# Attention stage: PSUM banks regrouped into a three-bank score ring and a two-slot ring shared by the row-maximum scores and the transposes

A Trainium2 kernel in raw Bass, reviewed for correctness before it was run.

## The reference

~~~python
import numpy as np
import jax
import jax.numpy as jnp
def _softmax(x, axis=-1):
    return jax.nn.softmax(x, axis=axis)
def _gelu(x):
    return jax.nn.gelu(x, approximate=True)
def _silu(x):
    return jax.nn.silu(x)
def _sigmoid(x):
    return jax.nn.sigmoid(x)
def _layernorm(x, axis=-1, eps=1e-05):
    m = jnp.mean(x, axis=axis, keepdims=True)
    v = jnp.var(x, axis=axis, keepdims=True)
    return (x - m) / jnp.sqrt(v + eps)
def _scatter_add(tgt, idx, src, axis=0):
    return tgt.at[idx].add(src)
def _segment_sum(src, seg, n):
    return jax.ops.segment_sum(src, seg, n)
kernel_name = 'mk_recurrent_d1_jaxref_r4_e95467'
def setup_inputs(seed: int=0):
    np.random.seed(seed)
    _w = jnp.asarray
    def _L0_attn_setup():
        import jax, jax.numpy as jnp
        import numpy as np
        NUM_HEADS = 16
        GROUP_SIZE = 4
        DIM = 256
        HEAD_DIM = DIM // NUM_HEADS
        NUM_GROUPS = max(1, NUM_HEADS // GROUP_SIZE)
        SCALE = HEAD_DIM ** (-0.5)
        key = jax.random.key(seed)
        k1, k2, k3, k4, k5 = jax.random.split(key, 5)
        B, T = (1, 1024)
        x = jax.random.normal(k1, (B, T, DIM), dtype=jnp.float32)
        Wq = jax.random.normal(k2, (DIM, NUM_HEADS * HEAD_DIM), dtype=jnp.float32) * DIM ** (-0.5)
        Wk = jax.random.normal(k3, (DIM, NUM_GROUPS * HEAD_DIM), dtype=jnp.float32) * DIM ** (-0.5)
        Wv = jax.random.normal(k4, (DIM, NUM_GROUPS * HEAD_DIM), dtype=jnp.float32) * DIM ** (-0.5)
        Wo = jax.random.normal(k5, (NUM_HEADS * HEAD_DIM, DIM), dtype=jnp.float32) * DIM ** (-0.5)
        return {'x': x, 'Wq': Wq, 'Wk': Wk, 'Wv': Wv, 'Wo': Wo}
    _L0_attn_in = _L0_attn_setup()
    def _L0_ffn_setup():
        import jax, jax.numpy as jnp
        import numpy as np
        DIM = 256
        HIDDEN = 768
        SCALE = 1.0 / 127.0
        def _dequant(w_int, dtype):
            return w_int.astype(dtype) * jnp.asarray(SCALE, dtype)
        key = jax.random.key(seed)
        k_x, k_g, k_u, k_d = jax.random.split(key, 4)
        x = jax.random.normal(k_x, (4, 512, DIM), dtype=jnp.float32)
        w_gate = jax.random.randint(k_g, (HIDDEN, DIM), -127, 128, dtype=jnp.int32)
        w_up = jax.random.randint(k_u, (HIDDEN, DIM), -127, 128, dtype=jnp.int32)
        w_down = jax.random.randint(k_d, (DIM, HIDDEN), -127, 128, dtype=jnp.int32)
        return {'x': x, 'w_gate': w_gate, 'w_up': w_up, 'w_down': w_down}
    _L0_ffn_in = _L0_ffn_setup()
    _d = {'L0_attn_x': _L0_attn_in['x'], 'L0_attn_Wq': _L0_attn_in['Wq'], 'L0_attn_Wk': _L0_attn_in['Wk'], 'L0_attn_Wv': _L0_attn_in['Wv'], 'L0_attn_Wo': _L0_attn_in['Wo'], 'L0_ffn_w_gate': _L0_ffn_in['w_gate'], 'L0_ffn_w_up': _L0_ffn_in['w_up'], 'L0_ffn_w_down': _L0_ffn_in['w_down']}
    _x0 = _d['L0_attn_x']
    _d['L0_attn_x'] = jax.random.normal(jax.random.fold_in(jax.random.key(seed), 1), (16, 1024, 256), dtype=_x0.dtype)
    del _x0
    return _d
def reference(L0_attn_x, L0_attn_Wq, L0_attn_Wk, L0_attn_Wv, L0_attn_Wo, L0_ffn_w_gate, L0_ffn_w_up, L0_ffn_w_down):
    def _L0_attn_ref(x, Wq, Wk, Wv, Wo):
        import jax, jax.numpy as jnp
        import numpy as np
        NUM_HEADS = 16
        GROUP_SIZE = 4
        DIM = 256
        HEAD_DIM = DIM // NUM_HEADS
        NUM_GROUPS = max(1, NUM_HEADS // GROUP_SIZE)
        SCALE = HEAD_DIM ** (-0.5)
        B, T, C = x.shape
        rep = NUM_HEADS // NUM_GROUPS
        q = (x @ Wq).reshape(B, T, NUM_HEADS, HEAD_DIM)
        k = (x @ Wk).reshape(B, T, NUM_GROUPS, HEAD_DIM)
        v = (x @ Wv).reshape(B, T, NUM_GROUPS, HEAD_DIM)
        k = jnp.repeat(k, rep, axis=2)
        v = jnp.repeat(v, rep, axis=2)
        scores = jnp.einsum('bqhd,bkhd->bhqk', q, k) * SCALE
        weights = jax.nn.softmax(scores, axis=-1)
        out = jnp.einsum('bhqk,bkhd->bqhd', weights, v)
        out = out.reshape(B, T, NUM_HEADS * HEAD_DIM)
        return out @ Wo
    def _L0_ffn_ref(x, w_gate, w_up, w_down):
        import jax, jax.numpy as jnp
        import numpy as np
        DIM = 256
        HIDDEN = 768
        SCALE = 1.0 / 127.0
        def _dequant(w_int, dtype):
            return w_int.astype(dtype) * jnp.asarray(SCALE, dtype)
        wg = _dequant(w_gate, x.dtype)
        wu = _dequant(w_up, x.dtype)
        wd = _dequant(w_down, x.dtype)
        gate = jnp.einsum('bsd,hd->bsh', x, wg)
        up = jnp.einsum('bsd,hd->bsh', x, wu)
        h = jax.nn.silu(gate) * up
        return jnp.einsum('bsh,dh->bsd', h, wd)
    x = L0_attn_x
    xn = _layernorm(x, axis=-1)
    s = _L0_attn_ref(xn, L0_attn_Wq, L0_attn_Wk, L0_attn_Wv, L0_attn_Wo)
    g = _silu(_L0_ffn_ref(xn, L0_ffn_w_gate, L0_ffn_w_up, L0_ffn_w_down))
    x = x + s * g
    return x
_drawn_inputs = setup_inputs
def setup_inputs(seed=0):
    import zlib
    import numpy as np
    out = dict(_drawn_inputs(seed))
    spreads = {}
    factors = {}
    for name, (base, spread) in spreads.items():
        noise = np.random.default_rng([zlib.crc32(name.encode()), seed]).standard_normal(out[name].shape)
        drawn = base * np.exp(spread * noise) if base else spread * noise
        out[name] = jnp.asarray(drawn.astype(out[name].dtype))
    for name, factor in factors.items():
        out[name] = (out[name] * factor).astype(out[name].dtype)
    return out
~~~

## The kernel before

This version passed the check below.

~~~python
from contextlib import ExitStack
import concourse.bass as bass
from concourse import mybir
ALU = mybir.AluOpType
ACT = mybir.ActivationFunctionType
AX = mybir.AxisListType
F32 = mybir.dt.float32
BF16 = mybir.dt.bfloat16
I32 = mybir.dt.int32
P = 128
BANK = 512
HEADS, GROUPS, HEAD_DIM = 16, 4, 16
PER_GROUP = HEADS // GROUPS
EPS = 1e-5
WEIGHT_SCALE = 1.0 / 127.0
SCORE_SCALE = HEAD_DIM ** -0.5
TERMS = [(0, 0), (0, 1), (0, 2), (1, 0), (1, 1), (2, 0)]
STACK = len(TERMS) * HEAD_DIM
ROWS = STACK + 3
def project(nc, psum, ident, x, w_q, w_k, w_v, w_gate_t, w_up_t, w_down_t, q_parts, k_parts, v_out, gate_out):
    tokens, dim = x.shape
    hidden = w_gate_t.shape[1]
    T = BANK // P
    CHUNKS = tokens // BANK
    KD = dim // P
    KH = hidden // P
    KV = GROUPS * HEAD_DIM
    assert KD == 2 and CHUNKS % 2 == 0 and T * KV <= BANK
    x_v = x.rearrange("(c t p) d -> c p t d", t=T, p=P)
    gate_v = gate_out.rearrange("(c t p) d -> c p t d", t=T, p=P)
    v_v = v_out.rearrange("(c t p) d -> c p t d", t=T, p=P)
    q_v = q_parts.rearrange("a (r p) (c n) -> c r p a n", p=P, n=BANK)
    k_v = k_parts.rearrange("a p (c n) -> c p a n", n=BANK)
    with ExitStack() as ctx:
        def sb(name, shape, dt=F32):
            return ctx.enter_context(nc.sbuf_tensor(name, shape, dt))
        def sem(name):
            return ctx.enter_context(nc.semaphore(name))
        wq = sb("wq", [P, KD, dim])
        wk = sb("wk", [P, KD, KV])
        wv = sb("wv", [P, KD, KV])
        w_int = sb("w_int", [P, 3, KD * hidden], I32)
        wg = sb("wg", [P, KD, hidden])
        wu = sb("wu", [P, KD, hidden])
        wd = sb("wd", [P, KH, dim])
        x_t = sb("x_t", [P, 2, T, dim])
        stats = sb("stats", [P, T, 6])
        moments = sb("moments", [P, T, 2])
        var_eps = sb("var_eps", [P, T])
        minus_half = sb("minus_half", [P, T])
        eps = sb("eps", [P, T])
        pause = sb("pause", [P, 1])
        rstd = sb("rstd", [P, T])
        xn = sb("xn", [P, T, dim])
        xn_t = sb("xn_t", [P, 2, KD, BANK])
        parts = sb("parts", [P, 3, 3, BANK], BF16)
        rest = sb("rest", [P, 3, BANK])
        v_t = sb("v_t", [P, T, KV])
        silu_gate = sb("silu_gate", [P, 2, BANK])
        h_t = sb("h_t", [P, 2, KH, BANK])
        gate_t = sb("gate_t", [P, T, dim])
        weights_in = sem("weights_in")
        weights_ready = sem("weights_ready")
        consts_ready = sem("consts_ready")
        x_in = [sem("x_in_even"), sem("x_in_odd")]
        stats_chain = sem("stats_chain")
        stats_done = sem("stats_done")
        var_done = sem("var_done")
        rstd_done = sem("rstd_done")
        xn_done = sem("xn_done")
        turned = sem("turned")
        xn_t_done = sem("xn_t_done")
        proj_done = sem("proj_done")
        high_done = sem("high_done")
        rest_done = sem("rest_done")
        mid_done = sem("mid_done")
        low_done = sem("low_done")
        v_done = sem("v_done")
        gate_up_done = sem("gate_up_done")
        silu_done = sem("silu_done")
        h_done = sem("h_done")
        down_done = sem("down_done")
        gate_done = sem("gate_done")
        qk_stored = sem("qk_stored")
        v_stored = sem("v_stored")
        gate_stored = sem("gate_stored")
        QK_STORES = 3 * 16
        turned0, xn0, xn_t0, v0, gate0, gate_up0, h0, rest0, low0, down0 = 1, 2, 1, 1, 2, KH * 2, 2, 1, 1, 1
        stored0 = 16
        block = ctx.enter_context(nc.Block())
        @block.sync
        def _(sp):
            sp.dma_start(wq[:], w_q.rearrange("(k p) n -> p k n", p=P)).then_inc(weights_in, 16)
            sp.dma_start(wk[:], w_k.rearrange("(k p) n -> p k n", p=P)).then_inc(weights_in, 16)
            sp.dma_start(wv[:], w_v.rearrange("(k p) n -> p k n", p=P)).then_inc(weights_in, 16)
            for n, (w, k) in enumerate(((w_gate_t, KD), (w_up_t, KD), (w_down_t, KH))):
                sp.dma_start(w_int[:, n, :].rearrange("p (k n) -> p k n", k=k),
                             w.rearrange("(k p) n -> p k n", p=P)).then_inc(weights_in, 16)
            sp.sem_inc(xn_done, xn0)
            sp.sem_inc(qk_stored, stored0)
            sp.sem_inc(v_stored, stored0)
            sp.sem_inc(gate_stored, stored0)
            def pair(i, last):
                for sub in range(2):
                    c = 2 * i + sub
                    if not last:
                        sp.wait_ge(xn_done, c + 1 + xn0)
                        sp.dma_start(x_t[:, sub], x_v[c + 2]).then_inc(x_in[sub], 16)
                    for r in range(3):
                        sp.wait_ge(low_done, 3 * c + r + 1 + 3 * low0)
                        dst, rows = (q_v[c, r], P) if r < 2 else (k_v[c], KV)
                        sp.dma_start(dst, parts[0:rows, r]).then_inc(qk_stored, 16)
                    sp.wait_ge(v_done, c + 1 + v0)
                    sp.dma_start(v_v[c], v_t[:]).then_inc(v_stored, 16)
                    sp.wait_ge(gate_done, 2 * c + 2 + gate0)
                    sp.dma_start(gate_v[c], gate_t[:]).then_inc(gate_stored, 16)
            for sub in range(2):
                sp.dma_start(x_t[:, sub], x_v[sub]).then_inc(x_in[sub], 16)
            with sp.Fori(0, CHUNKS // 2 - 1) as i:
                pair(i, False)
            pair(CHUNKS // 2 - 1, True)
            sp.wait_ge(qk_stored, QK_STORES * CHUNKS + stored0)
            sp.wait_ge(v_stored, 16 * CHUNKS + stored0)
            sp.wait_ge(gate_stored, 16 * CHUNKS + stored0)
        @block.vector
        def _(dve):
            dve.sem_inc(h_done, h0)
            dve.sem_inc(rest_done, rest0)
            nc.vector.memset(minus_half[:], -0.5).then_inc(consts_ready, 1)
            nc.vector.memset(eps[:], EPS).then_inc(consts_ready, 1)
            dve.wait_ge(weights_in, 6 * 16)
            for n, w in enumerate((wg, wu, wd)):
                nc.vector.tensor_scalar(w[:].rearrange("p k n -> p (k n)"), w_int[:, n, :], WEIGHT_SCALE, None,
                                        ALU.mult).then_inc(weights_ready, 1)
            def chunk(i, sub):
                c = 2 * i + sub
                dve.wait_ge(x_in[sub], 16 * i + 16)
                for t in range(T):
                    ins = nc.vector.bn_stats(stats[:, t], x_t[:, sub, t])
                ins.then_inc(stats_chain, 1)
                dve.wait_ge(stats_chain, c + 1)
                nc.vector.memset(pause[:], 0.0)
                for t in range(T):
                    ins = nc.vector.bn_aggr(moments[:, t], stats[:, t])
                ins.then_inc(stats_done, 1)
                dve.wait_ge(rstd_done, c + 1)
                dve.wait_ge(turned, 2 * c + turned0)
                for t in range(T):
                    ins = nc.vector.tensor_scalar(xn[:, t], x_t[:, sub, t], moments[:, t, 0:1], rstd[:, t:t + 1],
                                                  ALU.subtract, ALU.mult)
                ins.then_inc(xn_done, 1)
                for r in range(3):
                    n = P if r < 2 else KV
                    dve.wait_ge(high_done, 3 * c + r + 1)
                    dve.wait_ge(low_done, 3 * c + r - 2 + 3 * low0)
                    nc.vector.tensor_tensor(rest[0:n, r], psum[0:n, 2 + r % 2], parts[0:n, r, 0],
                                            ALU.subtract).then_inc(rest_done, 1)
                    dve.wait_ge(rest_done, 3 * c + r + 1 + rest0)
                    nc.vector.tensor_copy(parts[0:n, r, 1], rest[0:n, r]).then_inc(mid_done, 1)
                for m in range(KH):
                    dve.wait_ge(silu_done, KH * c + m + 1)
                    if m == 0:
                        dve.wait_ge(down_done, 2 * (c - 1) + 2 * down0)
                    nc.vector.tensor_tensor(h_t[:, sub, m], psum[:, 5 + 2 * (m % 2)], silu_gate[:, m % 2],
                                            ALU.mult).then_inc(h_done, 1)
            with dve.Fori(0, CHUNKS // 2) as i:
                for sub in range(2):
                    chunk(i, sub)
        @block.gpsimd
        def _(pool):
            pool.sem_inc(low_done, 3 * low0)
            pool.wait_ge(consts_ready, 2)
            with pool.Fori(0, CHUNKS // 2) as i:
                for sub in range(2):
                    c = 2 * i + sub
                    pool.wait_ge(stats_done, c + 1)
                    nc.gpsimd.tensor_tensor(var_eps[:], moments[:, :, 1], eps[:], ALU.add).then_inc(var_done, 1)
                    pool.wait_ge(var_done, c + 1)
                    nc.gpsimd.tensor_tensor(rstd[:], var_eps[:], minus_half[:], ALU.pow).then_inc(rstd_done, 1)
                    for r in range(3):
                        n = P if r < 2 else KV
                        pool.wait_ge(mid_done, 3 * c + r + 1)
                        nc.gpsimd.tensor_tensor(parts[0:n, r, 2], rest[0:n, r], parts[0:n, r, 1],
                                                ALU.subtract).then_inc(low_done, 1)
        @block.tensor
        def _(pe):
            pe.sem_inc(turned, turned0)
            pe.sem_inc(gate_up_done, gate_up0)
            pe.sem_inc(down_done, 2 * down0)
            pe.wait_ge(weights_ready, 3)
            with pe.Fori(0, CHUNKS // 2) as i:
                for sub in range(2):
                    c = 2 * i + sub
                    pe.wait_ge(xn_done, c + 1 + xn0)
                    pe.wait_ge(xn_t_done, 2 * c + xn_t0)
                    for k in range(KD):
                        for t in range(T):
                            ins = pe.transpose(psum[:, k, t * P:(t + 1) * P], xn[:, t, k * P:(k + 1) * P], ident[:])
                        ins.then_inc(turned, 1)
                    pe.wait_ge(xn_t_done, 2 * c + 2 + xn_t0)
                    for r in range(3):
                        if r < 2:
                            pe.wait_ge(gate_done, 2 * c - 1 + r + gate0)
                        else:
                            pe.wait_ge(rest_done, 3 * c + 1 + rest0)
                        for k in range(KD):
                            w = wq[:, k, r * P:(r + 1) * P] if r < 2 else wk[:, k]
                            ins = pe.matmul(psum[0:w.shape[1], 2 + r % 2], w, xn_t[:, sub, k],
                                            start=(k == 0), stop=(k == KD - 1))
                        ins.then_inc(proj_done, 1)
                    pe.wait_ge(rest_done, 3 * c + 2 + rest0)
                    for t in range(T):
                        for k in range(KD):
                            ins = pe.matmul(psum[:, 3, t * KV:(t + 1) * KV], xn_t[:, sub, k, t * P:(t + 1) * P],
                                            wv[:, k], start=(k == 0), stop=(k == KD - 1))
                    ins.then_inc(proj_done, 1)
                    for m in range(KH):
                        bank = 4 + 2 * (m % 2)
                        pe.wait_ge(h_done, KH * c + m - 1 + h0)
                        for half, w in enumerate((wg, wu)):
                            for k in range(KD):
                                ins = pe.matmul(psum[:, bank + half], w[:, k, m * P:(m + 1) * P], xn_t[:, sub, k],
                                                start=(k == 0), stop=(k == KD - 1))
                        ins.then_inc(gate_up_done, 1)
                    pe.wait_ge(h_done, KH * c + KH + h0)
                    pe.wait_ge(rest_done, 3 * c + 3 + rest0)
                    pe.wait_ge(v_done, c + 1 + v0)
                    for t in range(T):
                        for m in range(KH):
                            ins = pe.matmul(psum[:, 2 + t // 2, (t % 2) * dim:(t % 2 + 1) * dim],
                                            h_t[:, sub, m, t * P:(t + 1) * P], wd[:, m],
                                            start=(m == 0), stop=(m == KH - 1))
                        if t % 2 == 1:
                            ins.then_inc(down_done, 1)
        @block.scalar
        def _(act):
            act.sem_inc(xn_t_done, xn_t0)
            act.sem_inc(v_done, v0)
            act.sem_inc(gate_done, gate0)
            with act.Fori(0, CHUNKS // 2) as i:
                for sub in range(2):
                    c = 2 * i + sub
                    act.wait_ge(gate_up_done, KH * (c - 1) + gate_up0)
                    for k in range(KD):
                        act.wait_ge(turned, 2 * c + k + 1 + turned0)
                        nc.scalar.copy(xn_t[:, sub, k], psum[:, k]).then_inc(xn_t_done, 1)
                    act.wait_ge(qk_stored, QK_STORES * c + stored0)
                    for r in range(3):
                        n = P if r < 2 else KV
                        act.wait_ge(proj_done, 4 * c + r + 1)
                        nc.scalar.copy(parts[0:n, r, 0], psum[0:n, 2 + r % 2]).then_inc(high_done, 1)
                    act.wait_ge(proj_done, 4 * c + 4)
                    act.wait_ge(v_stored, 16 * c + stored0)
                    nc.scalar.copy(v_t[:].rearrange("p t n -> p (t n)"), psum[:, 3, 0:T * KV]).then_inc(v_done, 1)
                    for m in range(KH):
                        act.wait_ge(gate_up_done, KH * c + m + 1 + gate_up0)
                        act.wait_ge(h_done, KH * c + m - 1 + h0)
                        nc.scalar.activation(silu_gate[:, m % 2], psum[:, 4 + 2 * (m % 2)],
                                             ACT.Silu).then_inc(silu_done, 1)
                    act.wait_ge(gate_stored, 16 * c + stored0)
                    for n in range(2):
                        act.wait_ge(down_done, 2 * c + n + 1 + 2 * down0)
                        nc.scalar.activation(gate_t[:, 2 * n:2 * n + 2].rearrange("p t d -> p (t d)"),
                                             psum[:, 2 + n], ACT.Silu).then_inc(gate_done, 1)
def attend(nc, psum, ident, x, w_o, q_parts, k_parts, v_in, gate_in, out, batches):
    tokens, dim = x.shape
    seq = tokens // batches
    KT = seq // P
    HALVES = seq // BANK
    QT = BANK // P
    NR = 4
    STEP_UNITS = HALVES * KT
    assert HALVES == 2 and PER_GROUP == 4 and KT == 2 * QT and dim == 2 * P
    x_v = x.rearrange("(b t p) d -> b p t d", t=KT, p=P)
    gate_v = gate_in.rearrange("(b t p) d -> b p t d", t=KT, p=P)
    out_v = out.rearrange("(b t p) d -> b p t d", t=KT, p=P)
    q_v = q_parts.rearrange("a (g j d) (b n) -> a b g d j n", g=GROUPS, d=HEAD_DIM, n=seq)
    k_v = k_parts.rearrange("a (g d) (b n) -> a b g d n", g=GROUPS, n=seq)
    v_v = v_in.rearrange("(b t p) (g d) -> b g p t d", t=KT, p=P, g=GROUPS)
    with ExitStack() as ctx:
        def sb(name, shape, dt=F32):
            return ctx.enter_context(nc.sbuf_tensor(name, shape, dt))
        def sem(name):
            return ctx.enter_context(nc.semaphore(name))
        q_stack = sb("q_stack", [P, GROUPS, HALVES, PER_GROUP * BANK], BF16)
        k_stack = sb("k_stack", [P, GROUPS, seq], BF16)
        v_ones = sb("v_ones", [P, GROUPS, KT, 2 * HEAD_DIM])
        wo = sb("wo", [P, 2, dim])
        probs = sb("probs", [P, NR, PER_GROUP, BANK])
        minus_max = sb("minus_max", [P, HALVES, PER_GROUP * QT])
        max_rest = sb("max_rest", [PER_GROUP * QT, HALVES, P])
        max_parts = sb("max_parts", [PER_GROUP * QT, HALVES, 3, P], BF16)
        o_sum = sb("o_sum", [P, BANK])
        inv_sum = sb("inv_sum", [P, QT, PER_GROUP])
        o_norm = sb("o_norm", [P, KT, dim])
        o_norm_t = sb("o_norm_t", [P, 2, seq])
        x_b = sb("x_b", [P, KT, dim])
        gate_b = sb("gate_b", [P, KT, dim])
        y_b = sb("y_b", [P, KT, dim])
        ready = sem("ready")
        wo_in = sem("wo_in")
        loaded = [sem(f"loaded{g}") for g in range(GROUPS)]
        residual_in = sem("residual_in")
        max_in = [sem("max_in0"), sem("max_in1")]
        scores_done = sem("scores_done")
        exp_done = sem("exp_done")
        max_scores_done = sem("max_scores_done")
        max_done = sem("max_done")
        max_turned = sem("max_turned")
        split_chain = sem("split_chain")
        max_split = sem("max_split")
        turn_free = sem("turn_free")
        av_done = sem("av_done")
        o_copied = sem("o_copied")
        o_turned = sem("o_turned")
        inv_done = sem("inv_done")
        norm_turned = sem("norm_turned")
        norm_copied = sem("norm_copied")
        y_done = sem("y_done")
        gated = sem("gated")
        summed = sem("summed")
        stored = sem("stored")
        LOADS = (HALVES + 1) * len(TERMS) + 1
        SLOTS = GROUPS * STEP_UNITS
        exp0, max0, av0, copied0, turned0, summed0, stored0, gated0, max_in0 = 2, 1, NR, 1, 1, 1, 16, 4, 16
        TURNS = 2 * GROUPS * HALVES
        def max_slot(pe, g, half, unit, before):
            j, qt = unit // QT, unit % QT
            q0 = j * BANK + qt * P
            pe.wait_ge(max_done, before + max0)
            for kh in range(HALVES):
                ins = pe.matmul(psum[:, 4 + kh], q_stack[0:STACK, g, half, q0:q0 + P],
                                k_stack[0:STACK, g, kh * BANK:(kh + 1) * BANK], start=True, stop=True)
            ins.then_inc(max_scores_done, 1)
        block = ctx.enter_context(nc.Block())
        UNITS = PER_GROUP * QT
        @block.sync
        def _(sp):
            sp.dma_start(wo[:], w_o.rearrange("(k p) n -> p k n", p=P)).then_inc(wo_in, 16)
            sp.sem_inc(stored, stored0)
            for half in range(HALVES):
                sp.sem_inc(max_in[half], max_in0)
            def load_step(b, g):
                for t, (a, c) in enumerate(TERMS):
                    rows = slice(t * HEAD_DIM, (t + 1) * HEAD_DIM)
                    for half in range(HALVES):
                        sp.dma_start(q_stack[rows, g, half].rearrange("d (j n) -> d j n", n=BANK),
                                     q_v[a, b, g, :, :, half * BANK:(half + 1) * BANK]).then_inc(loaded[g], 16)
                    sp.dma_start(k_stack[rows, g], k_v[c, b, g]).then_inc(loaded[g], 16)
                sp.dma_start(v_ones[:, g, :, 0:HEAD_DIM], v_v[b, g]).then_inc(loaded[g], 16)
            def send_max(half, g, n):
                sp.wait_ge(max_split, n + 1)
                for a in range(3):
                    sp.dma_start(q_stack[STACK + a:STACK + a + 1, g, half],
                                 max_parts[:, half, a]).then_inc(max_in[half], 16)
            def batch(b, last):
                for g in range(GROUPS):
                    if not (last and g > 0):
                        sp.wait_ge(av_done, SLOTS * b + STEP_UNITS * g + av0)
                        load_step(b + (g > 0), (g + GROUPS - 1) % GROUPS)
                    if g == 1:
                        sp.wait_ge(summed, KT // 2 * b + summed0)
                        sp.dma_start(x_b[:], x_v[b]).then_inc(residual_in, 16)
                        sp.dma_start(gate_b[:], gate_v[b]).then_inc(residual_in, 16)
                    for half in range(HALVES):
                        hs = HALVES * g + half
                        if not (last and hs == GROUPS * HALVES - 1):
                            send_max(1 - half, (g + half) % GROUPS, GROUPS * HALVES * b + hs + 1)
                sp.wait_ge(summed, KT // 2 * (b + 1) + summed0)
                sp.dma_start(out_v[b], y_b[:]).then_inc(stored, 16)
            for g in range(GROUPS - 1):
                load_step(0, g)
            send_max(0, 0, 0)
            with sp.Fori(0, batches - 1) as b:
                batch(b, False)
            batch(batches - 1, True)
            sp.wait_ge(stored, 16 * batches + stored0)
        @block.tensor
        def _(pe):
            pe.sem_inc(av_done, av0)
            pe.wait_ge(ready, 2)
            for half in range(HALVES):
                pe.wait_ge(loaded[0], 16 * LOADS)
                for unit in range(UNITS):
                    max_slot(pe, 0, half, unit, half * UNITS + unit)
                if half == 0:
                    pe.wait_ge(max_done, UNITS + max0)
                    pe.transpose(psum[0:UNITS, 7, 0:P], minus_max[:, 0], ident[:]).then_inc(max_turned, 1)
            pe.wait_ge(wo_in, 16)
            def turn_max(half, n_max, n_x):
                pe.wait_ge(max_done, n_max + max0)
                pe.wait_ge(turn_free, n_x)
                pe.transpose(psum[0:UNITS, 7, 0:P], minus_max[:, half], ident[:]).then_inc(max_turned, 1)
            def turn_outputs(n_half, n_x):
                pe.wait_ge(o_copied, n_half + 1 + copied0)
                pe.wait_ge(turn_free, n_x)
                for qt in range(QT):
                    ins = pe.transpose(psum[:, 7, qt * P:(qt + 1) * P], o_sum[:, qt * P:(qt + 1) * P], ident[:])
                ins.then_inc(o_turned, 1)
            def weighted_values(g, kt, slot, n_half):
                pe.wait_ge(exp_done, 2 * slot + 2 + exp0)
                if kt == 0:
                    pe.wait_ge(o_copied, n_half + copied0)
                for j in range(PER_GROUP):
                    ins = pe.matmul(psum[32 * j:32 * j + 32, 6], v_ones[:, g, kt], probs[:, kt % NR, j],
                                    start=(kt == 0), stop=(kt == KT - 1))
                ins.then_inc(av_done, 1)
            def batch(b, last):
                halves0 = GROUPS * HALVES * b
                turns = 0
                for g in range(GROUPS):
                    for half in range(HALVES):
                        n_half = halves0 + HALVES * g + half
                        for kt in range(KT):
                            slot = SLOTS * b + (HALVES * g + half) * KT + kt
                            for pair in range(2):
                                if kt == 0 and pair == 0:
                                    pe.wait_ge(max_in[half], 3 * 16 * (GROUPS * b + g + 1) + max_in0)
                                    if g == 0 and half == 0:
                                        pe.wait_ge(gated, KT // 2 * b + gated0)
                                pe.wait_ge(exp_done, 2 * slot + pair - 1 + exp0)
                                for j in (2 * pair, 2 * pair + 1):
                                    ins = pe.matmul(psum[:, j], k_stack[0:ROWS, g, kt * P:(kt + 1) * P],
                                                    q_stack[0:ROWS, g, half, j * BANK:(j + 1) * BANK],
                                                    start=True, stop=True)
                                ins.then_inc(scores_done, 1)
                                if not (last and g == GROUPS - 1):
                                    if half == 0 and kt == 0 and pair == 0:
                                        pe.wait_ge(loaded[(g + 1) % GROUPS],
                                                   16 * LOADS * (b + 1 + (g + 1) // GROUPS))
                                    unit = 2 * kt + pair
                                    max_slot(pe, (g + 1) % GROUPS, half, unit,
                                             UNITS * (n_half + HALVES) + unit)
                                if pair == 0:
                                    if kt > 0:
                                        weighted_values(g, kt - 1, slot - 1, n_half)
                                    elif g or half:
                                        weighted_values(g - (half == 0), KT - 1, slot - 1, n_half - 1)
                            if kt == 1 and not (last and g == GROUPS - 1 and half == 1):
                                turn_max(1 - half, UNITS * (n_half + HALVES), TURNS * b + turns + 1)
                                turns += 1
                            if kt == 3 and (g or half):
                                turn_outputs(n_half - 1, TURNS * b + turns + 1)
                                turns += 1
                weighted_values(GROUPS - 1, KT - 1, SLOTS * (b + 1) - 1, n_half)
                turn_outputs(n_half, TURNS * b + turns + 1)
                turns += 1
                pe.wait_ge(turn_free, TURNS * b + turns + 1)
                pe.wait_ge(exp_done, 2 * SLOTS * (b + 1) + exp0)
                for hq in range(2):
                    for k in range(2):
                        for qt in range(QT):
                            ins = pe.transpose(psum[:, 2 * hq + k, qt * P:(qt + 1) * P],
                                               o_norm[:, hq * QT + qt, k * P:(k + 1) * P], ident[:])
                        ins.then_inc(norm_turned, 1)
                for n in range(KT // 2):
                    pe.wait_ge(norm_copied, 4 * b + (2 if n < 2 else 4))
                    for qt in (2 * n, 2 * n + 1):
                        for k in range(2):
                            ins = pe.matmul(psum[:, n, (qt % 2) * dim:(qt % 2 + 1) * dim],
                                            o_norm_t[:, k, qt * P:(qt + 1) * P], wo[:, k],
                                            start=(k == 0), stop=(k == 1))
                    ins.then_inc(y_done, 1)
            with pe.Fori(0, batches - 1) as b:
                batch(b, False)
            batch(batches - 1, True)
        @block.scalar
        def _(act):
            act.sem_inc(exp_done, exp0)
            act.sem_inc(o_copied, copied0)
            act.sem_inc(o_turned, turned0)
            def copy_output(n_half):
                act.wait_ge(av_done, KT * (n_half + 1) + av0)
                act.wait_ge(o_turned, n_half + turned0)
                nc.scalar.copy(o_sum[:], psum[:, 6]).then_inc(o_copied, 1)
            with act.Fori(0, batches) as b:
                for hs in range(GROUPS * HALVES):
                    n_half = GROUPS * HALVES * b + hs
                    for kt in range(KT):
                        slot = KT * n_half + kt
                        act.wait_ge(av_done, slot - NR + 1 + av0)
                        for pair in range(2):
                            act.wait_ge(scores_done, 2 * slot + pair + 1)
                            nc.scalar.activation(
                                probs[:, kt % NR, 2 * pair:2 * pair + 2].rearrange("p j n -> p (j n)"),
                                psum[:, 2 * pair:2 * pair + 2].rearrange("p j n -> p (j n)"),
                                ACT.Exp, scale=SCORE_SCALE).then_inc(exp_done, 1)
                        if kt == 0 and hs:
                            copy_output(n_half - 1)
                copy_output(n_half)
                for n in range(4):
                    act.wait_ge(norm_turned, 4 * b + n + 1)
                    nc.scalar.copy(o_norm_t[:, n % 2, (n // 2) * BANK:(n // 2 + 1) * BANK],
                                   psum[:, n]).then_inc(norm_copied, 1)
        @block.vector
        def _(dve):
            dve.sem_inc(max_done, max0)
            dve.sem_inc(gated, gated0)
            nc.vector.memset(k_stack[STACK:ROWS], 1.0).then_inc(ready, 1)
            nc.vector.memset(v_ones[:, :, :, HEAD_DIM:], 1.0).then_inc(ready, 1)
            def reduce_max(half, unit, n):
                dve.wait_ge(max_scores_done, n + 1)
                nc.vector.tensor_reduce(minus_max[:, half, unit:unit + 1],
                                        psum[:, 4:6].rearrange("p a n -> p (a n)"), AX.X, ALU.max,
                                        negate=True).then_inc(max_done, 1)
            def split_max(half, n, sent, n_free):
                dve.wait_ge(max_turned, n + 1)
                dve.wait_ge(max_in[half], 3 * 16 * sent + max_in0)
                turned = psum[0:UNITS, 7, 0:P]
                nc.vector.tensor_copy(max_parts[:, half, 0], turned).then_inc(split_chain, 1)
                dve.wait_ge(split_chain, 2 * n + 1)
                nc.vector.tensor_tensor(max_rest[:, half], turned, max_parts[:, half, 0],
                                        ALU.subtract).then_inc(turn_free, 1)
                dve.wait_ge(turn_free, n_free)
                nc.vector.tensor_copy(max_parts[:, half, 1], max_rest[:, half]).then_inc(split_chain, 1)
                dve.wait_ge(split_chain, 2 * n + 2)
                nc.vector.tensor_tensor(max_parts[:, half, 2], max_rest[:, half], max_parts[:, half, 1],
                                        ALU.subtract).then_inc(max_split, 1)
            def normalise(hs, n_half):
                g, half = hs // HALVES, hs % HALVES
                dve.wait_ge(o_turned, n_half + 1 + turned0)
                turned = psum[:, 7].rearrange("p (t j d) -> p t j d", j=PER_GROUP, d=2 * HEAD_DIM)
                nc.vector.reciprocal(inv_sum[:], turned[:, :, :, HEAD_DIM]).then_inc(inv_done, 1)
                dve.wait_ge(inv_done, n_half + 1)
                width = PER_GROUP * HEAD_DIM
                nc.vector.tensor_tensor(
                    o_norm[:, half * QT:(half + 1) * QT, g * width:(g + 1) * width]
                    .rearrange("p t (j d) -> p t j d", j=PER_GROUP),
                    turned[:, :, :, 0:HEAD_DIM],
                    inv_sum[:].unsqueeze(3).to_broadcast([P, QT, PER_GROUP, HEAD_DIM]),
                    ALU.mult).then_inc(turn_free, 1)
            for half in range(HALVES):
                for unit in range(UNITS):
                    reduce_max(half, unit, half * UNITS + unit)
                if half == 0:
                    split_max(0, 0, 0, 1)
            def batch(b, last):
                turns = 1
                for hs in range(GROUPS * HALVES):
                    g, half = hs // HALVES, hs % HALVES
                    n_half = GROUPS * HALVES * b + hs
                    for kt in range(KT):
                        if not (last and g == GROUPS - 1):
                            if kt == 0:
                                dve.wait_ge(max_turned, n_half + 1)
                            for unit in (2 * kt, 2 * kt + 1):
                                reduce_max(half, unit, UNITS * (n_half + HALVES) + unit)
                        if kt == 1 and not (last and hs == GROUPS * HALVES - 1):
                            turns += 1
                            split_max(1 - half, n_half + 1, GROUPS * b + g + half, TURNS * b + turns)
                        if kt == 3 and hs:
                            turns += 1
                            normalise(hs - 1, n_half - 1)
                normalise(hs, n_half)
                dve.wait_ge(residual_in, 32 * (b + 1))
                dve.wait_ge(stored, 16 * b + stored0)
                for n in range(KT // 2):
                    dve.wait_ge(y_done, KT // 2 * b + n + 1)
                    nc.vector.tensor_tensor(y_b[:, 2 * n:2 * n + 2].rearrange("p t d -> p (t d)"), psum[:, n],
                                            gate_b[:, 2 * n:2 * n + 2].rearrange("p t d -> p (t d)"),
                                            ALU.mult).then_inc(gated, 1)
            with dve.Fori(0, batches - 1) as b:
                batch(b, False)
            batch(batches - 1, True)
        @block.gpsimd
        def _(pool):
            pool.sem_inc(summed, summed0)
            with pool.Fori(0, batches) as b:
                for n in range(KT // 2):
                    pool.wait_ge(gated, KT // 2 * b + n + 1 + gated0)
                    tiles = slice(2 * n, 2 * n + 2)
                    nc.gpsimd.tensor_tensor(y_b[:, tiles], y_b[:, tiles], x_b[:, tiles], ALU.add).then_inc(summed, 1)
def build(nc, x, w_q, w_k, w_v, w_o, w_gate_t, w_up_t, w_down_t, out):
    batches, seq, dim = x.shape
    tokens = batches * seq
    q_parts = nc.dram_tensor("q_parts", (3, HEADS * HEAD_DIM, tokens), BF16).ap()
    k_parts = nc.dram_tensor("k_parts", (3, GROUPS * HEAD_DIM, tokens), BF16).ap()
    v_rows = nc.dram_tensor("v_rows", (tokens, GROUPS * HEAD_DIM), F32).ap()
    gate_rows = nc.dram_tensor("gate_rows", (tokens, dim), F32).ap()
    x_rows = x.rearrange("b t d -> (b t) d")
    out_rows = out.rearrange("b t d -> (b t) d")
    with ExitStack() as ctx:
        psum = ctx.enter_context(nc.psum_tensor("psum", [P, 8, BANK], F32))
        ident = ctx.enter_context(nc.sbuf_tensor("ident", [P, P], F32))
        ident_step = ctx.enter_context(nc.semaphore("ident_step"))
        with nc.Block() as block:
            @block.gpsimd
            def _(pool):
                nc.gpsimd.memset(ident[:], 0.0).then_inc(ident_step, 1)
                pool.wait_ge(ident_step, 1)
                nc.gpsimd.affine_select(out=ident[:], in_=ident[:], compare_op=ALU.not_equal, fill=1.0, base=0,
                                        pattern=[[-1, P]], channel_multiplier=1).then_inc(ident_step, 1)
                pool.wait_ge(ident_step, 2)
        project(nc, psum, ident, x_rows, w_q, w_k, w_v, w_gate_t, w_up_t, w_down_t,
                q_parts, k_parts, v_rows, gate_rows)
        attend(nc, psum, ident, x_rows, w_o, q_parts, k_parts, v_rows, gate_rows, out_rows, batches)
def kernel(**inputs):
    import numpy as np
    from concourse import bacc
    from concourse.bass_utils import run_bass_kernel_spmd
    nc = bacc.Bacc("TRN2", target_bir_lowering=False, num_devices=1)
    arrays = {
        "x": inputs["L0_attn_x"], "w_q": inputs["L0_attn_Wq"], "w_k": inputs["L0_attn_Wk"],
        "w_v": inputs["L0_attn_Wv"], "w_o": inputs["L0_attn_Wo"],
        "w_gate_t": np.transpose(inputs["L0_ffn_w_gate"]), "w_up_t": np.transpose(inputs["L0_ffn_w_up"]),
        "w_down_t": np.transpose(inputs["L0_ffn_w_down"]),
    }
    arrays = {name: np.ascontiguousarray(a) for name, a in arrays.items()}
    args = [nc.dram_tensor(name, a.shape, mybir.dt.from_np(a.dtype), kind="ExternalInput").ap()
            for name, a in arrays.items()]
    out = nc.dram_tensor("out", arrays["x"].shape, F32, kind="ExternalOutput").ap()
    build(nc, *args, out)
    r = run_bass_kernel_spmd(nc, [arrays], core_ids=[0])
    return r.results[0]["out"]
~~~

## The change

The attention stage lays out its eight PSUM banks anew. Scores rotate through three single banks, with one exponential per head, and the weighted values accumulate in the fourth. The other four banks form two slots that alternate among the row-maximum scores, the transposes of the maxima and the transposes of the outputs. TensorE can then write one maximum slot while VectorE reduces the other, and a single semaphore, `ring_free`, counts the releases in order.

~~~diff
--- before.py
+++ after.py
@@ -304,13 +304,12 @@
         max_in = [sem("max_in0"), sem("max_in1")]
         scores_done = sem("scores_done")
         exp_done = sem("exp_done")
         max_scores_done = sem("max_scores_done")
-        max_done = sem("max_done")
         max_turned = sem("max_turned")
         split_chain = sem("split_chain")
         max_split = sem("max_split")
-        turn_free = sem("turn_free")
+        ring_free = sem("ring_free")
         av_done = sem("av_done")
         o_copied = sem("o_copied")
         o_turned = sem("o_turned")
         inv_done = sem("inv_done")
@@ -321,20 +320,26 @@
         summed = sem("summed")
         stored = sem("stored")
         LOADS = (HALVES + 1) * len(TERMS) + 1
         SLOTS = GROUPS * STEP_UNITS
-        exp0, max0, av0, copied0, turned0, summed0, stored0, gated0, max_in0 = 2, 1, NR, 1, 1, 1, 16, 4, 16
-        TURNS = 2 * GROUPS * HALVES
-        def max_slot(pe, g, half, unit, before):
+        exp0, ring0, av0, copied0, turned0, summed0, stored0, gated0, max_in0 = 3, 2, NR, 1, 1, 1, 16, 4, 16
+        S_BANKS = 3
+        O_BANK = 3
+        UNITS = PER_GROUP * QT
+        RING_BEFORE = HALVES * UNITS + 1
+        RING_USES = GROUPS * HALVES * (UNITS + 2)
+        assert RING_USES % 2 == 0
+        def ring_bank(n):
+            return 4 + 2 * (n % 2)
+        def max_slot(pe, g, half, unit, ring, ring_at):
             j, qt = unit // QT, unit % QT
             q0 = j * BANK + qt * P
-            pe.wait_ge(max_done, before + max0)
+            pe.wait_ge(ring_free, ring - 1 + ring0)
             for kh in range(HALVES):
-                ins = pe.matmul(psum[:, 4 + kh], q_stack[0:STACK, g, half, q0:q0 + P],
+                ins = pe.matmul(psum[:, ring_bank(ring_at) + kh], q_stack[0:STACK, g, half, q0:q0 + P],
                                 k_stack[0:STACK, g, kh * BANK:(kh + 1) * BANK], start=True, stop=True)
             ins.then_inc(max_scores_done, 1)
         block = ctx.enter_context(nc.Block())
-        UNITS = PER_GROUP * QT
         @block.sync
         def _(sp):
             sp.dma_start(wo[:], w_o.rearrange("(k p) n -> p k n", p=P)).then_inc(wo_in, 16)
             sp.sem_inc(stored, stored0)
@@ -378,76 +383,75 @@
         @block.tensor
         def _(pe):
             pe.sem_inc(av_done, av0)
             pe.wait_ge(ready, 2)
+            pe.wait_ge(loaded[0], 16 * LOADS)
             for half in range(HALVES):
-                pe.wait_ge(loaded[0], 16 * LOADS)
                 for unit in range(UNITS):
-                    max_slot(pe, 0, half, unit, half * UNITS + unit)
-                if half == 0:
-                    pe.wait_ge(max_done, UNITS + max0)
-                    pe.transpose(psum[0:UNITS, 7, 0:P], minus_max[:, 0], ident[:]).then_inc(max_turned, 1)
+                    max_slot(pe, 0, half, unit, half * UNITS + unit, half * UNITS + unit)
+            pe.wait_ge(ring_free, 2 * UNITS - 1 + ring0)
+            pe.transpose(psum[0:UNITS, ring_bank(2 * UNITS), 0:P], minus_max[:, 0], ident[:]).then_inc(max_turned, 1)
             pe.wait_ge(wo_in, 16)
-            def turn_max(half, n_max, n_x):
-                pe.wait_ge(max_done, n_max + max0)
-                pe.wait_ge(turn_free, n_x)
-                pe.transpose(psum[0:UNITS, 7, 0:P], minus_max[:, half], ident[:]).then_inc(max_turned, 1)
-            def turn_outputs(n_half, n_x):
+            def turn_outputs(n_half, ring, ring_at):
                 pe.wait_ge(o_copied, n_half + 1 + copied0)
-                pe.wait_ge(turn_free, n_x)
+                pe.wait_ge(ring_free, ring - 1 + ring0)
                 for qt in range(QT):
-                    ins = pe.transpose(psum[:, 7, qt * P:(qt + 1) * P], o_sum[:, qt * P:(qt + 1) * P], ident[:])
+                    ins = pe.transpose(psum[:, ring_bank(ring_at), qt * P:(qt + 1) * P],
+                                       o_sum[:, qt * P:(qt + 1) * P], ident[:])
                 ins.then_inc(o_turned, 1)
             def weighted_values(g, kt, slot, n_half):
-                pe.wait_ge(exp_done, 2 * slot + 2 + exp0)
+                pe.wait_ge(exp_done, PER_GROUP * (slot + 1) + exp0)
                 if kt == 0:
                     pe.wait_ge(o_copied, n_half + copied0)
                 for j in range(PER_GROUP):
-                    ins = pe.matmul(psum[32 * j:32 * j + 32, 6], v_ones[:, g, kt], probs[:, kt % NR, j],
+                    ins = pe.matmul(psum[32 * j:32 * j + 32, O_BANK], v_ones[:, g, kt], probs[:, kt % NR, j],
                                     start=(kt == 0), stop=(kt == KT - 1))
                 ins.then_inc(av_done, 1)
+            def scores(b, g, half, kt, j, slot, at):
+                pe.wait_ge(exp_done, PER_GROUP * slot + j - S_BANKS + 1 + exp0)
+                pe.matmul(psum[:, (PER_GROUP * at + j) % S_BANKS], k_stack[0:ROWS, g, kt * P:(kt + 1) * P],
+                          q_stack[0:ROWS, g, half, j * BANK:(j + 1) * BANK],
+                          start=True, stop=True).then_inc(scores_done, 1)
             def batch(b, last):
                 halves0 = GROUPS * HALVES * b
-                turns = 0
+                at, base = RING_BEFORE, RING_USES * b
                 for g in range(GROUPS):
                     for half in range(HALVES):
                         n_half = halves0 + HALVES * g + half
+                        maxima = not (last and g == GROUPS - 1)
                         for kt in range(KT):
-                            slot = SLOTS * b + (HALVES * g + half) * KT + kt
-                            for pair in range(2):
-                                if kt == 0 and pair == 0:
-                                    pe.wait_ge(max_in[half], 3 * 16 * (GROUPS * b + g + 1) + max_in0)
-                                    if g == 0 and half == 0:
-                                        pe.wait_ge(gated, KT // 2 * b + gated0)
-                                pe.wait_ge(exp_done, 2 * slot + pair - 1 + exp0)
-                                for j in (2 * pair, 2 * pair + 1):
-                                    ins = pe.matmul(psum[:, j], k_stack[0:ROWS, g, kt * P:(kt + 1) * P],
-                                                    q_stack[0:ROWS, g, half, j * BANK:(j + 1) * BANK],
-                                                    start=True, stop=True)
-                                ins.then_inc(scores_done, 1)
-                                if not (last and g == GROUPS - 1):
-                                    if half == 0 and kt == 0 and pair == 0:
+                            at_slot = (HALVES * g + half) * KT + kt
+                            slot = SLOTS * b + at_slot
+                            if kt == 0:
+                                pe.wait_ge(max_in[half], 3 * 16 * (GROUPS * b + g + 1) + max_in0)
+                                if g == 0 and half == 0:
+                                    pe.wait_ge(gated, KT // 2 * b + gated0)
+                            for j in range(PER_GROUP):
+                                scores(b, g, half, kt, j, slot, at_slot)
+                                if j % 2 == 0 and maxima:
+                                    if half == 0 and kt == 0 and j == 0:
                                         pe.wait_ge(loaded[(g + 1) % GROUPS],
                                                    16 * LOADS * (b + 1 + (g + 1) // GROUPS))
-                                    unit = 2 * kt + pair
-                                    max_slot(pe, (g + 1) % GROUPS, half, unit,
-                                             UNITS * (n_half + HALVES) + unit)
-                                if pair == 0:
+                                    max_slot(pe, (g + 1) % GROUPS, half, 2 * kt + j // 2, base + at, at)
+                                    at += 1
+                                if j == 1:
                                     if kt > 0:
                                         weighted_values(g, kt - 1, slot - 1, n_half)
                                     elif g or half:
                                         weighted_values(g - (half == 0), KT - 1, slot - 1, n_half - 1)
                             if kt == 1 and not (last and g == GROUPS - 1 and half == 1):
-                                turn_max(1 - half, UNITS * (n_half + HALVES), TURNS * b + turns + 1)
-                                turns += 1
+                                pe.wait_ge(ring_free, base + at - (1 if maxima else 0) + ring0)
+                                pe.transpose(psum[0:UNITS, ring_bank(at), 0:P], minus_max[:, 1 - half],
+                                             ident[:]).then_inc(max_turned, 1)
+                                at += 1
                             if kt == 3 and (g or half):
-                                turn_outputs(n_half - 1, TURNS * b + turns + 1)
-                                turns += 1
+                                turn_outputs(n_half - 1, base + at, at)
+                                at += 1
                 weighted_values(GROUPS - 1, KT - 1, SLOTS * (b + 1) - 1, n_half)
-                turn_outputs(n_half, TURNS * b + turns + 1)
-                turns += 1
-                pe.wait_ge(turn_free, TURNS * b + turns + 1)
-                pe.wait_ge(exp_done, 2 * SLOTS * (b + 1) + exp0)
+                turn_outputs(n_half, base + at, at)
+                at += 1
+                assert last or at == RING_BEFORE + RING_USES
+                pe.wait_ge(ring_free, base + at + ring0)
                 for hq in range(2):
                     for k in range(2):
                         for qt in range(QT):
                             ins = pe.transpose(psum[:, 2 * hq + k, qt * P:(qt + 1) * P],
@@ -471,21 +475,20 @@
             act.sem_inc(o_turned, turned0)
             def copy_output(n_half):
                 act.wait_ge(av_done, KT * (n_half + 1) + av0)
                 act.wait_ge(o_turned, n_half + turned0)
-                nc.scalar.copy(o_sum[:], psum[:, 6]).then_inc(o_copied, 1)
+                nc.scalar.copy(o_sum[:], psum[:, O_BANK]).then_inc(o_copied, 1)
             with act.Fori(0, batches) as b:
                 for hs in range(GROUPS * HALVES):
                     n_half = GROUPS * HALVES * b + hs
                     for kt in range(KT):
                         slot = KT * n_half + kt
                         act.wait_ge(av_done, slot - NR + 1 + av0)
-                        for pair in range(2):
-                            act.wait_ge(scores_done, 2 * slot + pair + 1)
-                            nc.scalar.activation(
-                                probs[:, kt % NR, 2 * pair:2 * pair + 2].rearrange("p j n -> p (j n)"),
-                                psum[:, 2 * pair:2 * pair + 2].rearrange("p j n -> p (j n)"),
-                                ACT.Exp, scale=SCORE_SCALE).then_inc(exp_done, 1)
+                        for j in range(PER_GROUP):
+                            act.wait_ge(scores_done, PER_GROUP * slot + j + 1)
+                            nc.scalar.activation(probs[:, kt % NR, j],
+                                                 psum[:, (PER_GROUP * (KT * hs + kt) + j) % S_BANKS],
+                                                 ACT.Exp, scale=SCORE_SCALE).then_inc(exp_done, 1)
                         if kt == 0 and hs:
                             copy_output(n_half - 1)
                 copy_output(n_half)
                 for n in range(4):
@@ -493,66 +496,68 @@
                     nc.scalar.copy(o_norm_t[:, n % 2, (n // 2) * BANK:(n // 2 + 1) * BANK],
                                    psum[:, n]).then_inc(norm_copied, 1)
         @block.vector
         def _(dve):
-            dve.sem_inc(max_done, max0)
+            dve.sem_inc(ring_free, ring0)
             dve.sem_inc(gated, gated0)
             nc.vector.memset(k_stack[STACK:ROWS], 1.0).then_inc(ready, 1)
             nc.vector.memset(v_ones[:, :, :, HEAD_DIM:], 1.0).then_inc(ready, 1)
-            def reduce_max(half, unit, n):
+            def reduce_max(half, unit, n, ring_at):
                 dve.wait_ge(max_scores_done, n + 1)
+                bank = ring_bank(ring_at)
                 nc.vector.tensor_reduce(minus_max[:, half, unit:unit + 1],
-                                        psum[:, 4:6].rearrange("p a n -> p (a n)"), AX.X, ALU.max,
-                                        negate=True).then_inc(max_done, 1)
-            def split_max(half, n, sent, n_free):
+                                        psum[:, bank:bank + 2].rearrange("p a n -> p (a n)"), AX.X, ALU.max,
+                                        negate=True).then_inc(ring_free, 1)
+            def split_max(half, n, sent, ring, ring_at):
                 dve.wait_ge(max_turned, n + 1)
                 dve.wait_ge(max_in[half], 3 * 16 * sent + max_in0)
-                turned = psum[0:UNITS, 7, 0:P]
+                turned = psum[0:UNITS, ring_bank(ring_at), 0:P]
                 nc.vector.tensor_copy(max_parts[:, half, 0], turned).then_inc(split_chain, 1)
                 dve.wait_ge(split_chain, 2 * n + 1)
                 nc.vector.tensor_tensor(max_rest[:, half], turned, max_parts[:, half, 0],
-                                        ALU.subtract).then_inc(turn_free, 1)
-                dve.wait_ge(turn_free, n_free)
+                                        ALU.subtract).then_inc(ring_free, 1)
+                dve.wait_ge(ring_free, ring + 1 + ring0)
                 nc.vector.tensor_copy(max_parts[:, half, 1], max_rest[:, half]).then_inc(split_chain, 1)
                 dve.wait_ge(split_chain, 2 * n + 2)
                 nc.vector.tensor_tensor(max_parts[:, half, 2], max_rest[:, half], max_parts[:, half, 1],
                                         ALU.subtract).then_inc(max_split, 1)
-            def normalise(hs, n_half):
+            def normalise(hs, n_half, ring, ring_at):
                 g, half = hs // HALVES, hs % HALVES
+                dve.wait_ge(ring_free, ring + ring0)
                 dve.wait_ge(o_turned, n_half + 1 + turned0)
-                turned = psum[:, 7].rearrange("p (t j d) -> p t j d", j=PER_GROUP, d=2 * HEAD_DIM)
+                turned = psum[:, ring_bank(ring_at)].rearrange("p (t j d) -> p t j d", j=PER_GROUP, d=2 * HEAD_DIM)
                 nc.vector.reciprocal(inv_sum[:], turned[:, :, :, HEAD_DIM]).then_inc(inv_done, 1)
                 dve.wait_ge(inv_done, n_half + 1)
                 width = PER_GROUP * HEAD_DIM
                 nc.vector.tensor_tensor(
                     o_norm[:, half * QT:(half + 1) * QT, g * width:(g + 1) * width]
                     .rearrange("p t (j d) -> p t j d", j=PER_GROUP),
                     turned[:, :, :, 0:HEAD_DIM],
                     inv_sum[:].unsqueeze(3).to_broadcast([P, QT, PER_GROUP, HEAD_DIM]),
-                    ALU.mult).then_inc(turn_free, 1)
+                    ALU.mult).then_inc(ring_free, 1)
             for half in range(HALVES):
                 for unit in range(UNITS):
-                    reduce_max(half, unit, half * UNITS + unit)
-                if half == 0:
-                    split_max(0, 0, 0, 1)
+                    reduce_max(half, unit, half * UNITS + unit, half * UNITS + unit)
+            split_max(0, 0, 0, 2 * UNITS, 2 * UNITS)
             def batch(b, last):
-                turns = 1
+                at, base = RING_BEFORE, RING_USES * b
                 for hs in range(GROUPS * HALVES):
                     g, half = hs // HALVES, hs % HALVES
                     n_half = GROUPS * HALVES * b + hs
                     for kt in range(KT):
                         if not (last and g == GROUPS - 1):
                             if kt == 0:
                                 dve.wait_ge(max_turned, n_half + 1)
                             for unit in (2 * kt, 2 * kt + 1):
-                                reduce_max(half, unit, UNITS * (n_half + HALVES) + unit)
+                                reduce_max(half, unit, UNITS * (n_half + HALVES) + unit, at)
+                                at += 1
                         if kt == 1 and not (last and hs == GROUPS * HALVES - 1):
-                            turns += 1
-                            split_max(1 - half, n_half + 1, GROUPS * b + g + half, TURNS * b + turns)
+                            split_max(1 - half, n_half + 1, GROUPS * b + g + half, base + at, at)
+                            at += 1
                         if kt == 3 and hs:
-                            turns += 1
-                            normalise(hs - 1, n_half - 1)
-                normalise(hs, n_half)
+                            normalise(hs - 1, n_half - 1, base + at, at)
+                            at += 1
+                normalise(hs, n_half, base + at, at)
                 dve.wait_ge(residual_in, 32 * (b + 1))
                 dve.wait_ge(stored, 16 * b + stored0)
                 for n in range(KT // 2):
                     dve.wait_ge(y_done, KT // 2 * b + n + 1)
~~~

## The check

The check is the build for the chip, then a run in the instruction-level simulator with its race detector on. The run must end, and the outputs must be finite and agree with the reference within bounds. The ways it can end:

A. it passes
B. a data race: two accesses to the same memory (SBUF, PSUM or DRAM) that nothing orders, a PSUM bank conflict among them
C. a semaphore race: a wait that different increments can meet, or an increment or clear that is not ordered with a wait and can change what the wait sees
D. deadlock or hang: instructions wait on each other for ever, whether the build finds the cycle, the simulator stops, or the run times out
E. NaN or inf turns up in an output or on the way
F. wrong values: finite, but they differ from the reference by more than the check allows
G. a read of memory that was never written or still holds another tile's data, or an access out of bounds
H. the build refuses the kernel: no space, an operand or instruction that the hardware rules do not allow, or a check of the builder such as low-precision accumulation
I. the chip stops the program with an error

## The review, before the run

Only `attend` changes. `UNITS` is 16, `RING_BEFORE` is 33 and `RING_USES` is 144.

**Ring order on both engines.**
- Before the loop, TensorE makes 32 maximum slots and one transpose, uses 0 to 32. VectorE makes 32 reduces and `split_max(0, 0, 0, 2 * UNITS, 2 * UNITS)`, in the same order.
- In a batch, half 0 has 16 slots and one turn of maxima. Halves 1 to 7 have 18 uses each, and one output turn follows: 17 + 126 + 1 = 144.
- VectorE advances `at` under the same conditions: two reduces per `kt`, the split at `kt == 1`, the normalise at `kt == 3`.
- The last batch drops the maxima of group 3 and the split of half 7 on both sides.
- 144 is even, so the static `ring_bank(at)` agrees across trips. The last use of a batch is 176 (bank 4) and the next is 177 (bank 6).

**Ring release.** `pe.wait_ge(ring_free, ring - 1 + ring0)` means uses up to `ring - 2` are released, which is the previous holder of that bank pair. Use 0 waits for 1, and the initial increment gives 2. All increments come from VectorE in program order. `split_max` releases on its second and last PSUM read, with the first ordered by `split_chain`. `normalise` releases on its last read.

**`minus_max`.** With maxima, the turn waits for uses up to `at - 2`. The half being turned ended at `at - 5`, so it is covered. Without maxima (last batch, half 6), its last reduce is use `at - 1`, and the wait rises by one through `- (1 if maxima else 0)`. Overwriting is held by `max_turned >= n_half + 1`.

**`inv_sum`.** In the last batch two normalises are neighbours in the ring, and TensorE's wait covers only `ring - 2`. The added `dve.wait_ge(ring_free, ring + ring0)` orders the earlier read before the new reciprocal. `max_rest` has `ring + 1 + ring0`, reached only by its own subtract.

**Score banks.** For index m the wait is `exp_done >= m + 1` with `exp0` 3, so exponentials up to m - 3 are finished. ScalarE uses `PER_GROUP * (KT * hs + kt) + j`, the same index as TensorE. A batch has 256 scores and 256 % 3 = 1, so the rotation breaks at the batch edge: index 255 and the next index 0 both use bank 0. The final `weighted_values` waits for all 256 exponentials of the batch, and the next batch first waits for `gated`, so this is safe. The same wait replaces the removed `exp_done` wait before the output transposes.

**Bank 3.** The weighted values now share it with the output transposes and projection. `turn_outputs` waits for the ScalarE copy before those transposes. `gated` covers the last VectorE read before the next batch. Each accumulation opens with `start=(kt == 0)`, in its own quadrant per head.

**Deadlock.**
- A split holds a ring slot while waiting for `max_in`. The count it needs is one TensorE has already awaited in an earlier half, or the initial 16, so it cannot close a cycle.
- `copy_output` needs the previous half's last weighted values, issued after `j == 1` of `kt == 0`. Scores 2 and 3 then need only exponentials that precede the copy.
- SyncE's waits are unchanged and still fed.

**Other.** `scores_done` reaches 4096 and `exp_done` 4099, below the 4864 that `loaded` already reached. Every ring read covers columns that were written. `probs` reuse still waits on `av_done`. No reference to `max_done`, `turn_free` or `TURNS` remains. The arithmetic is unchanged.

The least trusted place is the shared ring in the last batch, where the maxima stop and neighbouring uses lose their spacing. Both exposed hazards there have explicit waits.

Chances: A 88%, B 4%, C 2%, D 3%, E 0.5%, F 1%, G 0.5%, H 0.8%, I 0.2%.

Forecast: A.

## The result

The version passed the check.

## Why

The version passed, and the printed code accounts for it. A ring use numbered u is released when `ring_free` reaches u + 1 + `ring0`, with `ring0` equal to 2. All these increments come from VectorE in program order.

**Bank reuse in the ring.** TensorE waits with `pe.wait_ge(ring_free, ring - 1 + ring0)`, which means that use `ring - 2` is released. That is the last holder of the same bank pair, because `ring_bank` alternates between banks 4 and 6. An initial increment of 3, with the waits left as they are, would have let TensorE write a pair that VectorE was still reading.

**Agreement of the two counts.** Both engines advance `at` under matching conditions. A full batch makes 17 + 7 × 18 + 1 = 144 uses, and `assert RING_USES % 2 == 0` keeps the static bank valid on every trip. An odd count would have put the first use of a trip on the bank pair of the last use before it, which that use's own wait does not cover; the edge would then rest on `pe.wait_ge(ring_free, base + at + ring0)` at the end of the batch.

**The last batch.** Here `at` is 140 when half 6 begins; the use numbers below leave out `base`. The final reduce into `minus_max` is use 139 and the transpose that reads it is use 140. `base + at - (1 if maxima else 0) + ring0` subtracts nothing in this case, so use 139 is released first. Always subtracting 1 would have covered only use 138, and the transpose could have read a column still being written.

The output transposes are then uses 141, 142 and 143, with no reduce between them. TensorE's wait for use 142 covers only use 140, so `o_turned` alone does not show that the multiply of use 141 has finished reading `inv_sum`. `dve.wait_ge(ring_free, ring + ring0)` in `normalise` closes that, and closes it again for use 143. Without the line, the reciprocal would overwrite `inv_sum` unordered with that read.

**Score banks.** Score m waits for `exp_done` at m + 1. With `exp0` at 3, the exponential of score m - 3 has finished. Both engines compute the bank from the index inside the batch.

The rotation breaks at the edge of a batch: scores 255 and 256 both use bank 0, while the wait for 256 alone covers exponential 253. The edge is held by the last `weighted_values`, which waits for `PER_GROUP * (slot + 1) + exp0`. The next batch also waits on `gated`. Had the next batch's scores been issued ahead of those waits, bank 0 could have been overwritten during an exponential.

**Bank 3.** The accumulation opens after `pe.wait_ge(o_copied, n_half + copied0)`. The closing transposes come after `turn_outputs`, which waits for ScalarE's copy of the last half. The projections into bank 3 wait for `norm_copied`, and the next batch waits for the last VectorE read through `gated`.

**Progress.** A split waits for `max_in` while it holds a ring slot. TensorE awaited the same count one half earlier in its own order, or the initial 16 supplies it, so the split adds no cycle.

The evidence is two passing versions and the code. No run with one of these waits removed is shown, so each broken form above is reasoned and not run. The pass does not show whether every wait is needed, or whether the new layout is faster.

## On a chip

The pass leaves open the timing on silicon and the gain from the second ring slot; nothing shown measures either. The Trainium skill's PSUM page says that two engines on one bank and quadrant at once raise an error on the chip and can corrupt data, so the semaphore order counted from the code must hold there too; no chip run is shown.

## The review in hindsight

The forecast of A was right. Two steps decided it: numbering the ring uses on both engines, and then asking which use each wait covers where the maxima stop. That led to `(1 if maxima else 0)` and to the added wait in `normalise`, the two places where the usual spacing is lost. The review also saw that 256 is not a multiple of 3 and found the waits that hold the batch edge.

Two counts are inexact. The review says that the half being turned "ended at `at - 5`"; in half 0 of a batch it ended at `at - 6`, because a transpose follows its last reduce, and the wait covers that too. The review also says "In the last batch two normalises are neighbours in the ring". In fact three stand in a row, uses 141, 142 and 143, so the added wait does its work twice. The conclusion is unaffected, because the wait runs in every call of `normalise`.

## What to carry to other kernels

When a single buffer becomes a ring of two slots, a wait for the slot's previous holder no longer says that the use just before has finished. List every side buffer, such as a statistic or a reciprocal, that relied on the stricter order, and give it its own wait. Then count the uses on both engines in the last trip, where skipped work removes the spacing, and check that a static slot index still fits at each loop edge.
